# A change to a kernel

A Trainium2 kernel in raw Bass. Each change is traced through the code before it is run; then its result is given, and at the end why.

## The inputs

From the reference program:

~~~python
kernel_name = 'mk_prb_d1_jaxref_r8_c470a9'
~~~

The reference program's inputs, by name, type and shape:

~~~text
L0_attn_x: float32 [16, 512, 128]
L0_attn_Wq: float32 [128, 1024]
L0_attn_Wk: float32 [128, 1024]
L0_attn_Wv: float32 [128, 1024]
L0_attn_Wo: float32 [1024, 128]
L0_attn_bo: float32 [128]
L0_attn_rel_pos_bias: float32 [16, 128]
L0_ffn_wqkv: float32 [2, 128, 1536]
L0_ffn_q_scale: float32 [2, 64]
L0_ffn_k_scale: float32 [2, 64]
L0_ffn_wo: float32 [2, 512, 128]
L0_ffn_ln_g: float32 [2, 128]
L0_ffn_ln_b: float32 [2, 128]
L0_ffn_w1: float32 [2, 128, 682]
L0_ffn_b1: float32 [2, 682]
L0_ffn_w2: float32 [2, 341, 128]
L0_ffn_b2: float32 [2, 128]
~~~

## The kernel

This version passes the check below. Parts that the changes do not touch are left out, as marked.

~~~python
import numpy as np
import concourse.bass as bass
from concourse import mybir
from contextlib import ExitStack
F32 = mybir.dt.float32
F32R = mybir.dt.float32r
ALU = mybir.AluOpType
ACT = mybir.ActivationFunctionType
AX = mybir.AxisListType
P = 128
B, T, D = 16, 512, 128
TT = T // P
NT = B * TT
H, DH = 16, 64
HP = H // 2
HD = H * DH
# ... lines 17 to 19 left out
LN_EPS = 1e-5
FH = 8
FI = FH * DH
FC = FI // P
WIN = 64
HID = 341
CH = [128, 128, 85]
DEPTH = 2
LOFF = [0, 128, 384, 768]
LSZ = 1280
# ... lines 30 to 36 stand in the diff
    return b * per + k
def pair_slots(eng, slot, extra=0):
    for b in range(B):
        for p in range(HP):
            slot(b, p, b % 2)
    for p in range(extra):
        slot(B, p, 0)
def has_scores(b):
    return not isinstance(b, int) or b < B
def has_next(b):
    return not isinstance(b, int) or b < B - 1
def lagging(b, p, par, lag):
    if p >= lag:
        out = (b, p - lag, par)
    elif isinstance(b, int) and b == 0:
        return None
    else:
        out = (b - 1, p - lag + HP, 1 - par)
    return None if isinstance(out[0], int) and out[0] >= B else out
def leading(b, p, par):
    if not has_scores(b) or (p == HP - 1 and not has_next(b)):
# ... lines 58 to 72 stand in the diff
    xf, ident, bank = c["xf"], c["ident"], c["bank"]
    with ExitStack() as ctx:
        def sb(name, shape, dt=F32):
            return ctx.enter_context(nc.sbuf_tensor(name, shape, dt))
        def sem(name):
            return ctx.enter_context(nc.semaphore(name))
        wq_hi, wq_lo = sb("wq_hi", [P, HD], F32R), sb("wq_lo", [P, HD], F32R)
        wk_hi, wk_lo = sb("wk_hi", [P, HD], F32R), sb("wk_lo", [P, HD], F32R)
        wv_hi, wv_lo = sb("wv_hi", [P, HD], F32R), sb("wv_lo", [P, HD], F32R)
        wo = sb("wo_pairs", [P, HP, D])
        bo_b = sb("bo_b", [P, D])
        bias_tab = sb("bias_tab", [P, H, T])
# ... lines 85 to 89 left out
        xb = sb("xb", [P, 2, TT, D])
        yacc = sb("yacc", [P, TT, D])
        xn = sb("xn", [P, TT, D])
        xT_hi, xT_lo = sb("xT_hi", [P, 2, T], F32R), sb("xT_lo", [P, 2, T], F32R)
        q_hi, q_lo = sb("q_hi", [P, 2, T], F32R), sb("q_lo", [P, 2, T], F32R)
        k_hi, k_lo = sb("k_hi", [P, 2, T], F32R), sb("k_lo", [P, 2, T], F32R)
        v = sb("v", [P, TT, HD])
        L = sb("L", [P, RING, 2, LSZ])
        nmax = sb("nmax", [P, RING, 2, TT])
        rsum = sb("rsum", [P, RING, 2, TT])
        rinv = sb("rinv", [P, RING, 2, TT])
        PT = sb("PT", [P, 5, T])
        o = sb("o", [P, 4, T])
        Lf = L[:].rearrange("p r h k -> p (r h k)")
        raw = Lf[:, 0:3 * HD]
# ... lines 105 to 113 stand in the diff
        s_bo = sem("bo_loaded")
        s_rel = sem("rel_loaded")
        s_ext = sem("ext_built")
        s_extd = sem("ext_in_dram")
        s_hank = [sem(f"hankel_loaded{n}") for n in range(4)]
        s_flip = sem("flip_built")
        s_tabp = sem("table_product_done")
        s_tab = sem("bias_tab_near")
        s_far = sem("bias_tab_far")
        s_whi = [sem("wq_hi_out"), sem("wk_hi_out"), sem("wv_hi_out")]
# ... lines 124 to 137 left out
        s_XT, s_XTh, s_XTl = sem("xT_done"), sem("xT_hi_out"), sem("xT_lo_out")
        s_q, s_qh, s_ql = sem("q_done"), sem("q_hi_out"), sem("q_lo_out")
        s_k, s_kh, s_kl = sem("k_done"), sem("k_hi_out"), sem("k_lo_out")
        s_V, s_Ve = sem("v_done"), sem("v_out")
        s_S = [sem("scores_a_done"), sem("scores_b_done")]
        s_L = sem("logits_done")
        s_E = sem("exp_done")
# ... lines 145 to 147 left out
        s_C = {"D": sem("probsT_out_dve"), "A": sem("probsT_out_act")}
        s_PV = [sem("pv_a_done"), sem("pv_b_done")]
        s_O = sem("heads_out")
        s_Y = sem("y_done")
        s_Ya = sem("y_added")
# ... lines 153 to 156 left out
        def copy_fill(eng, copy, engine, tail, k, how=()):
            hb, h, _ = tail
            n = (T, T, T, T, T)[k]
            eng.wait_ge(s_T, at(hb, 5 * HP, 5 * h + k + 1))
            for a in range(2):
                eng.wait_ge(s_PV[a], at(hb, HP, h))
            copy(PT[:, k, 0:n], ps_t[(h + k) % 2][:, 0:n], *how).then_inc(s_C[engine], 1)
        @block.sync
        def _(sp):
            def weight(n, W):
                sp.dma_start(raw[:, n * HD:n * HD + HD], W).then_inc(s_w[n], 16)
            def hankel_rows(n):
                sp.dma_start(hankel[:, 4 * n:4 * n + 4, :],
# ... lines 170 to 181 left out
            sp.dma_start(wo[:], Wo.rearrange("(c p) n -> p c n", p=P)).then_inc(s_wo, 16)
            def turn(b, par):
                if not isinstance(b, int) or b < B - 2:
                    sp.wait_ge(s_Ya, at(b, HP, 2))
                    sp.dma_start(xb[:, par], xv[:, bass.ds(b * TT + 2 * TT, TT), :]).then_inc(s_x[par], 16)
                for half in range(2):
                    sp.wait_ge(s_Ya, at(b, HP, 7 + half))
                    sp.dma_start(ov[:, bass.ds(b * TT + 2 * half, 2), :],
                                 yacc[:, 2 * half:2 * half + 2, :]).then_inc(s_out[half], 16)
            for b in range(B):
                turn(b, b % 2)
            for half in range(2):
                sp.wait_ge(s_out[half], 16 * B)
        @block.gpsimd
        def _(pool):
            nc.gpsimd.memset(ident[:], 0.0).then_inc(s_id0, 1)
            nc.gpsimd.memset(flip, 0.0).then_inc(s_id0, 1)
# ... lines 199 to 202 left out
            nc.gpsimd.affine_select(out=flip, in_=flip, compare_op=ALU.not_equal, fill=1.0, base=1 - P,
# ... lines 204 to 208 left out
            def keep(b, par):
# ... lines 210 to 212 left out
                nc.gpsimd.tensor_tensor(xb[:, par], xb[:, par], bo_b[:].unsqueeze(1).to_broadcast([P, TT, D]),
                                        ALU.add).then_inc(s_xbo, 1)
            def far(n):
                pool.wait_ge(s_tab, n + 1)
                two = bias_tab[:, 2 * n:2 * n + 2, :]
                nc.gpsimd.tensor_copy(two[:, :, 0:T - 2 * P],
                                      two[:, :, T - 2 * P:T - 2 * P + 1].to_broadcast([P, 2, T - 2 * P])).then_inc(s_far, 1)
# ... lines 220 to 228 left out
            def slot(b, p, par):
                if isinstance(b, int) and b == 0 and p < 2:
                    for n in range(3 * p + 2, 3 * p + 5):
                        far(n)
                before = lagging(b, p, par, 1)
                if before is not None:
                    hb, h, _ = before
                    pool.wait_ge(s_R, at(hb, HP, h + 1))
                    pool.sem_inc(s_gate_pool, 1)
                    for a in range(2):
                        for i in range(TT):
                            t = L[:, h % RING, a, LOFF[i]:LOFF[i] + (i + 1) * P]
                            nc.gpsimd.tensor_scalar(t, t, rinv[:, h % RING, a, i:i + 1], 1.0, ALU.mult,
                                                    ALU.mult).then_inc(s_N, 1)
                if p == 2 and has_scores(b) and has_next(b):
                    scale_of(b + 1)
                if p == 4 and has_scores(b) and has_next(b):
                    keep(b + 1, 1 - par)
            pair_slots(pool, slot, 1)
        @block.scalar
        def _(act):
            act.dma_start(ext[:, P:P + NREL], rel).then_inc(s_rel, 16)
            act.dma_start(bo_b[:], bo.partition_broadcast(P)).then_inc(s_bo, 16)
            for n, hi in enumerate((wq_hi, wk_hi)):
                act.wait_ge(s_w[n], 16)
                nc.scalar.activation(hi[:], raw[:, n * HD:n * HD + HD], ACT.Copy).then_inc(s_whi[n], 1)
# ... lines 255 to 261 stand in the diff
                nc.scalar.activation(xT_hi[:, par, :], ps_item[:], ACT.Copy).then_inc(s_XTh, 1)
            def high(lead, s_done, hi, s_high, src=ps_item):
                lb, h, _ = lead
                act.wait_ge(s_done, at(lb, HP, h + 1))
                act.wait_ge(s_S[0], at(lb, 4 * HP, 4 * (h - 1)))
                act.wait_ge(s_S[1], at(lb, 4 * HP, 4 * (h - 1)))
                nc.scalar.activation(hi[:, h % 2, :], src[:], ACT.Copy).then_inc(s_high, 1)
            def value_out(item, src=ps_item):
                vb, n, _ = item
                half, t = divmod(n, TT)
                act.wait_ge(s_V, at(vb, HP, n + 1))
                for a in range(2):
                    act.wait_ge(s_PV[a], at(vb, HP, 4 * half + 4 - HP))
                nc.scalar.activation(v[:, t, half * 512:half * 512 + 512], src[:], ACT.Copy).then_inc(s_Ve, 1)
            xT_high(0, 0)
            high((0, 0, 0), s_q, q_hi, s_qh, ps_q0)
# ... lines 278 to 284 stand in the diff
                lead = leading(b, p, par)
                item = value_item(b, p, par)
# ... lines 287 to 331 stand in the diff
            def gate_dve():
                dve.sem_inc(s_gate_dve, 1)
            def statistics(b, par):
                dve.wait_ge(s_x[par], at(b, 8, 16 - 8 * par) if not isinstance(b, int) else 16 * (b // 2 + 1))
                for t in range(TT):
                    nc.vector.bn_stats(stats[:, t, :], xb[:, par, t, :]).then_inc(s_st, 1)
                dve.wait_ge(s_st, at(b, TT, TT))
                gate_dve()
                for t in range(TT):
                    nc.vector.bn_aggr(mv[:, t, :], stats[:, t, :]).then_inc(s_mv, 1)
# ... lines 342 to 350 left out
            def xT_low(b, par):
                dve.wait_ge(s_XTh, at(b, 1, 1))
                dve.wait_ge(s_S[1], at(b, 4 * HP, -4 * HP))
                nc.vector.tensor_tensor(xT_lo[:, par, :], ps_item[:], xT_hi[:, par, :].bitcast(F32),
                                        ALU.subtract).then_inc(s_XTl, 1)
            def low(lead, s_high, hi, lo, s_low, src=ps_item):
                lb, h, _ = lead
                dve.wait_ge(s_high, at(lb, HP, h + 1))
                nc.vector.tensor_tensor(lo[:, h % 2, :], src[:], hi[:, h % 2, :].bitcast(F32),
                                        ALU.subtract).then_inc(s_low, 1)
# ... lines 361 to 365 left out
            nc.vector.tensor_tensor(wq_lo[:], raw[:, 0:HD], wq_hi[:].bitcast(F32), ALU.subtract).then_inc(s_wlo[0], 1)
            normalise(0, 0)
            dve.wait_ge(s_whi[1], 1)
            nc.vector.tensor_tensor(wk_lo[:], raw[:, HD:2 * HD], wk_hi[:].bitcast(F32), ALU.subtract).then_inc(s_wlo[1], 1)
            xT_low(0, 0)
            low((0, 0, 0), s_qh, q_hi, q_lo, s_ql, ps_q0)
            low((0, 0, 0), s_kh, k_hi, k_lo, s_kl, ps_k0)
            dve.wait_ge(s_wlo[2], 1)
            def slot(b, p, par):
                tail = lagging(b, p, par, LAG)
                lead = leading(b, p, par)
                step = y_step(b, p, par)
# ... lines 378 to 412 stand in the diff
                    dve.wait_ge(s_Y, at(yb, HP, j + 1))
                    if j < 2:
# ... lines 415 to 430 stand in the diff
                    normalise(b + 1, 1 - par)
            pair_slots(dve, slot, 4)
        @block.tensor
        def _(pe):
            def product(out, a, b):
                nc.tensor.matmul(out, a[0], b[0], start=True, stop=False)
                nc.tensor.matmul(out, a[1], b[0], start=False, stop=False)
                return nc.tensor.matmul(out, a[0], b[1], start=False, stop=True)
            def transpose_x(b):
                pe.wait_ge(s_xn, at(b, TT, TT))
                for t in range(TT):
                    last = nc.tensor.transpose(ps_item[:, t * P:t * P + P], xn[:, t, :], ident[:])
                last.then_inc(s_XT, 1)
            def project(lead, hi, lo, s_done, out=ps_item):
                _, h, par = lead
                col = slice(h * P, h * P + P)
# ... lines 447 to 454 stand in the diff
                half, t = divmod(n, TT)
                tok, col = slice(t * P, t * P + P), slice(half * 512, half * 512 + 512)
                product(out[:], (xT_hi[:, par, tok], xT_lo[:, par, tok]),
                        (wv_hi[:, col], wv_lo[:, col])).then_inc(s_V, 1)
            pe.wait_ge(s_id, 1)
            transpose_x(0)
            pe.wait_ge(s_XTl, 1)
            pe.wait_ge(s_wlo[0], 1)
            project((0, 0, 0), wq_hi, wq_lo, s_q, ps_q0)
            pe.wait_ge(s_wlo[1], 1)
            project((0, 0, 0), wk_hi, wk_lo, s_k, ps_k0)
            pe.wait_ge(s_flip, 1)
# ... lines 467 to 473 stand in the diff
                lead = leading(b, p, par)
                item = value_item(b, p, par)
                step = y_step(b, p, par)
                def scores(i):
                    if not has_scores(b):
                        return
# ... lines 480 to 492 stand in the diff
                def transposes(k):
                    if tail is None:
                        return
                    hb, h, _ = tail
                    if k < 2:
                        pe.wait_ge(s_N, at(hb, 8 * HP, 8 * h + 4 * k + 4))
                        free = (hb, h - 1, k + 4)
                    else:
                        free = (hb, h, k - 1)
                    pe.wait_ge(s_C[COPIER[free[2] - 1]], copies(free[0], free[1], COPIER[free[2] - 1], free[2]))
                    if isinstance(hb, int) and (hb, h) == (0, 0) and k == 0:
                        pe.wait_ge(s_tab, H // 2)
                    blocks = ([(0, 0, i) for i in range(4)], [(1, 0, i) for i in range(4)],
                              [(0, 1, 1), (0, 1, 2), (0, 1, 3), (0, 3, 3)], [(1, 1, 1), (1, 1, 2), (1, 1, 3), (1, 3, 3)],
                              [(0, 2, 2), (0, 2, 3), (1, 2, 2), (1, 2, 3)])[k]
                    for n, (a, j, i) in enumerate(blocks):
                        last = nc.tensor.transpose(ps_t[(h + k) % 2][:, n * P:n * P + P],
                                                   L[:, h % RING, a, LOFF[i] + j * P:LOFF[i] + j * P + P], ident[:])
                    last.then_inc(s_T, 1)
                def heads_out():
                    if tail is None:
                        return
# ... lines 515 to 521 stand in the diff
                            pe.wait_ge(s_C[COPIER[f]], copies(hb, h, COPIER[f], f + 1))
                        for a in range(2):
                            fill, off = places[a]
                            head = (2 * h + a) * DH
                            last = nc.tensor.matmul(ps_o[DH * a:DH * a + DH, j * P:T], v[:, j, head:head + DH],
                                                    PT[:, fill, off:off + T - j * P], start=(j == 0), stop=(step_ == 3))
                            if step_ == 3:
                                last.then_inc(s_PV[a], 1)
                def y_share():
                    if step is None:
                        return
                    yb, j, _ = step
# ... lines 534 to 587 stand in the diff
        for t in range(TT):
            slot(b, t)
    for n in range(lag):
        slot(B + n // TT, n % TT)
def tile_back(b, t, lag):
    up, ht = divmod(t - lag, TT)
    hb = b + up if up else b
    if isinstance(hb, int) and not 0 <= hb < B:
        return None
    return hb, ht
def batch_slots(eng, slot, lag):
    for b in range(B + lag):
        slot(b, b % 2)
def batch_back(b, lag):
    if isinstance(b, int) and not 0 <= b - lag < B:
        return None
    return b - lag
def load_shifted(sp, hs, xf, b, t, s_hs):
    x_t = xf[:, bass.ds(b * TT + t, 1), :].squeeze(1)
    half = D // 2
    sp.dma_start(hs[:, t, 0:half], x_t[:, 0:half]).then_inc(s_hs, 16)
    sp.dma_start(hs[1:P, t, half:D], x_t[0:P - 1, half:D]).then_inc(s_hs, 16)
    if t > 0:
        x_p = xf[:, bass.ds(b * TT + t - 1, 1), :].squeeze(1)
        sp.dma_start(hs[0:1, t, half:D], x_p[P - 1:P, half:D]).then_inc(s_hs, 16)
def load_shifted_batch(sp, hs, xf, b, r, s_hs):
    x_b = xf[:, bass.ds(b * TT, TT), :]
    half = D // 2
    sp.dma_start(hs[:, r, :, 0:half], x_b[:, :, 0:half]).then_inc(s_hs, 16)
    sp.dma_start(hs[1:P, r, :, half:D], x_b[0:P - 1, :, half:D]).then_inc(s_hs, 16)
    sp.dma_start(hs[0:1, r, 1:TT, half:D], x_b[P - 1:P, 0:TT - 1, half:D]).then_inc(s_hs, 16)
def shifted_count(t):
    return 48 if t > 0 else 32
def load_attention_weights(eng, c, d, l, s):
    def row(a):
        return a[bass.ds(l, 1), :].to_broadcast([P, DH])
    eng.dma_start(c["wqkv"][:], d["wqkv"][bass.ds(l, 1), :, :].squeeze(0)).then_inc(s, 16)
    eng.dma_start(c["wo4"][:], d["wo"][bass.ds(l, 1), :, :].squeeze(0).rearrange("(c p) n -> p c n", p=P)).then_inc(s, 16)
    eng.dma_start(c["qk_scale"][:, 0, :], row(d["q_scale"])).then_inc(s, 16)
    eng.dma_start(c["qk_scale"][:, 1, :], row(d["k_scale"])).then_inc(s, 16)
def local_attention(nc, c, d, l, w):
    xf, ident, bank, hs, sem = c["xf"], c["ident"], c["bank"], c["hs"], w["attn"]
    ps_q, ps_k, ps_v, ps_s, ps_t, ps_o = bank[0], bank[1], bank[2], bank[3:5], bank[5:7], bank[7]
# ... lines 631 to 633 left out
    L, rmax, nmax, rsum, rinv, PT, OT = (w[n] for n in ("L", "rmax", "nmax", "rsum", "rinv", "PT", "OT"))
# ... lines 635 to 638 left out
    def _(sp):
# ... lines 640 to 652 left out
        def slot(b, t):
            if not isinstance(b, int) or 0 < b < B:
# ... lines 655 to 671 left out
    def _(pool):
# ... lines 673 to 680 left out
        def slot(b, t):
# ... lines 682 to 694 left out
            if three is not None:
                tb, tt = three
                pool.wait_ge(sem["rinv_even"], at(tb, TT, tt + 1))
                a = L[:, tt % 2, 0]
# ... lines 699 to 710 left out
    def _(act):
        def slot(b, t):
# ... lines 713 to 720 left out
            def exps(a, tile):
                if tile is None:
                    return
                ob, ot = tile
                act.wait_ge(sem["nmax"], at(ob, TT, ot + 1))
                act.wait_ge(sem["PT_done"], at(ob, 2 * TT, 2 * (ot - 1)))
                for k in range(FC):
                    nc.scalar.activation(L[:, ot % 2, a, k, :], ps_s[a][:, k * P:k * P + P], ACT.Exp,
                                         bias=nmax[:, ot % 2, a, k:k + 1], scale=rn[:, ot % 2, 2 * k + a:2 * k + a + 1],
                                         accum_out=rsum[:, ot % 2, a, k:k + 1]).then_inc(sem[("exp_even", "exp_odd")[a]], 1)
            def rotated_out(k):
# ... lines 732 to 738 left out
                nc.scalar.activation(dst, ps_t[k][:].rearrange("p (c q) -> p c q", c=FC), ACT.Copy).then_inc(
                    sem[("qT_out", "kT_out")[k]], 1)
            def probs_out(a):
# ... lines 742 to 747 left out
                nc.scalar.activation(PT[:, a].rearrange("p k q -> p (k q)"), ps_t[a][:], ACT.Copy).then_inc(sem[f"PT_out{a}"], 1)
            if now is not None:
                act.wait_ge(sem["hT_done"], at(b, TT, t + 1))
                act.wait_ge(sem["v_done"], at(b, TT, t - 1))
                nc.scalar.activation(hT_hi[:, t % 2, :], ps_q[:, 0:P], ACT.Copy).then_inc(sem["hT_hi"], 1)
            exps(1, three)
# ... lines 754 to 756 left out
            if four is not None:
# ... lines 758 to 761 left out
                nc.scalar.activation(OT[:], ps_o[:].rearrange("p (c q) -> p c q", c=FC), ACT.Copy).then_inc(sem["OT_out"], 1)
            if one is not None:
# ... lines 764 to 767 left out
                nc.scalar.activation(v[:, vt, :], ps_v[:], ACT.Copy).then_inc(sem["v_out"], 1)
# ... lines 769 to 771 left out
            exps(0, two)
        tile_slots(act, slot)
    @block.vector
    def _(dve):
# ... lines 776 to 779 left out
        def slot(b, t):
            now, one, two, three, four, five = (tile_back(b, t, k) for k in range(6))
            def inverse(a, tile):
# ... lines 783 to 786 left out
                nc.vector.reciprocal(rinv[:, tt % 2, a, :], rsum[:, tt % 2, a, :]).then_inc(sem[("rinv_even", "rinv_odd")[a]], 1)
            def table_product(k, n):
# ... lines 789 to 791 left out
                src, name = (ps_q, ps_k)[k], ("q_products", "k_products")[k]
# ... lines 793 to 795 left out
                ins = nc.vector.tensor_tensor(ab[:, it % 2, k, n, :].rearrange("p (h e) -> p h e", h=FH),
                                              src[:].rearrange("p (h e) -> p h e", h=FH),
# ... lines 798 to 809 left out
            def maxima(a):
# ... lines 811 to 814 left out
                if a == 0:
                    dve.wait_ge(sem["nmax"], at(ob, TT, ot))
                nc.vector.tensor_reduce(rmax[:, a, :], ps_s[a][:].rearrange("p (k j) -> p k j", k=FC), AX.X,
# ... lines 818 to 825 left out
            if four is not None:
                tb, tt = four
                dve.wait_ge(sem["rinv_odd"], at(tb, TT, tt + 1))
                a = L[:, tt % 2, 1]
# ... lines 830 to 834 left out
            if three is not None:
# ... lines 836 to 840 left out
                nc.vector.scalar_tensor_tensor(out=nmax[:, ot % 2], in0=rmax[:], scalar=-1.0,
                                               in1=rn[:, ot % 2, 0:FH].rearrange("p (k a) -> p a k", a=2),
                                               op0=ALU.mult, op1=ALU.mult).then_inc(sem["nmax"], 1)
            table_product(0, 1)
            if five is not None:
# ... lines 846 to 848 left out
                nc.vector.tensor_tensor(a, ps_o[:, 0:D], a, ALU.add).then_inc(sem["x_out"], 1)
# ... lines 850 to 866 left out
    def _(pe):
        pe.wait_ge(sem["w_lo"], 1)
        def slot(b, t):
            now, one, two, three, four, five = (tile_back(b, t, k) for k in range(6))
            def project(k, ps, tile):
                ib, it = tile
                col = slice(k * FI, k * FI + FI)
                nc.tensor.matmul(ps[:], hT_hi[:, it % 2, :], w_hi[:, col], start=True, stop=False)
                nc.tensor.matmul(ps[:], hT_lo[:, it % 2, :], w_hi[:, col], start=False, stop=False)
                return nc.tensor.matmul(ps[:], hT_hi[:, it % 2, :], w_lo[:, col], start=False, stop=True)
            def rotated_T(k, tile):
# ... lines 878 to 885 left out
                for n in range(FC):
                    last = nc.tensor.transpose(ps_t[k][:, n * P:n * P + P], qkr[:, ot % 2, k, n * P:n * P + P], ident[:])
                last.then_inc(sem[("qT_done", "kT_done")[k]], 1)
            def scores():
                if three is None:
                    return
                ob, ot = three
                for a in range(2):
                    pe.wait_ge(sem[("exp_even", "exp_odd")[a]], at(ob, FC * TT, FC * ot))
                    nc.tensor.matmul(ps_s[a][:].rearrange("p (k j) -> p k j", k=FC), ident_r[:],
                                     mask[:, min(ot, 1), :].unsqueeze(1).to_broadcast([P, FC, P]), start=True, stop=False,
                                     skip_group_check=True)
                pe.wait_ge(sem["qT_out"], at(ob, TT, ot + 1))
                pe.wait_ge(sem["kT_out"], at(ob, TT, ot + 1))
                pe.sem_inc(w["gate_pe"], 1)
                for k in range(FC):
                    for half in range(2):
                        for a in range(2):
                            r, q, o = slice(DH * a, DH * a + DH), slice(WIN * half, WIN * half + WIN), ot * P + WIN * half
                            last = nc.tensor.matmul(ps_s[a][q, k * P:k * P + P], qT[r, k, q], kT[r, k, o:o + P],
                                                    start=False, stop=(k == FC - 1), skip_group_check=True)
                            if k == FC - 1 and half == 1:
                                last.then_inc(sem[("scores_even", "scores_odd")[a]], 1)
            def probs_T(a):
# ... lines 910 to 915 left out
                for k in range(FC):
                    last = nc.tensor.transpose(ps_t[a][:, k * P:k * P + P], L[:, tt % 2, a, k, :], ident[:])
                last.then_inc(sem["PT_done"], 1)
            def values():
# ... lines 920 to 929 left out
                for k in range(FC):
                    for half in range(2):
                        for a in range(2):
                            head, q = slice((2 * k + a) * DH, (2 * k + a) * DH + DH), slice(WIN * half, WIN * half + WIN)
                            o = k * P + WIN * half
                            last = nc.tensor.matmul(ps_o[DH * a:DH * a + DH, o:o + WIN], (vm, v)[half][:, tt, head],
                                                    PT[:, a, k, q], start=True, stop=True)
                            if k == FC - 1 and half == 1:
                                last.then_inc(sem[("pv_even", "pv_odd")[a]], 1)
            if one is not None:
                ib, it = one
                pe.wait_ge(sem["hT_lo"], at(ib, TT, it + 1))
                project(0, ps_q, one).then_inc(sem["q_done"], 1)
            rotated_T(1, three)
            if one is not None:
                pe.wait_ge(sem["k_squared"], at(ib, TT, it))
                pe.wait_ge(sem["k_products"], at(ib, TT, it))
                project(1, ps_k, one).then_inc(sem["k_done"], 1)
            scores()
            probs_T(0)
            probs_T(1)
            if five is not None:
                xb, xt = five
                pe.wait_ge(sem["OT_out"], at(xb, TT, xt + 1))
                for k in range(FC):
                    last = nc.tensor.matmul(ps_o[:, 0:D], OT[:, k, :], c["wo4"][:, k, :], start=(k == 0), stop=(k == FC - 1))
                last.then_inc(sem["wo_done"], 1)
            if one is not None:
                pe.wait_ge(sem["v_out"], at(ib, TT, it))
                project(2, ps_v, one).then_inc(sem["v_done"], 1)
# ... lines 960 to 969 left out
def gated_mlp(nc, c, d, l, w):
    xf, ident, bank, sem = c["xf"], c["ident"], c["bank"], w["mlp"]
    ps_g, ps_a, ps_t, ps_y = bank[0:3], bank[3:6], bank[6], bank[7]
# ... lines 973 to 978 left out
    def _(sp):
        load_attention_weights(sp, c, d, 1 - l, sem["weights"])
        def slot(b, r):
            if isinstance(b, int) and (b < 2 or b >= B):
# ... lines 983 to 1011 left out
    def _(act):
        def slot(b, r):
            one, two = batch_back(b, 1), batch_back(b, 2)
            def gelu(j):
# ... lines 1016 to 1020 left out
                nc.scalar.activation(G[0:n, j, :], ps_g[j][0:n, :], ACT.Gelu, bias=c["b1"][0:n, 3 + j:4 + j]).then_inc(sem["gelu"], 1)
            gelu(0)
            if one is not None:
                act.wait_ge(sem["T_done"], at(one, 1, 1))
                act.wait_ge(sem["hT_lo"], at(one, 1, 0))
                nc.scalar.activation(hT[:], ps_t[:], ACT.Identity, scale=c["ln"][:, 0:1], bias=c["ln"][:, 1:2]).then_inc(sem["hT_out"], 1)
                act.wait_ge(sem["ga_done"], at(one, 6, -6))
                nc.scalar.activation(hT_hi[:, 1 - r, :], ps_t[:], ACT.Identity, scale=c["ln"][:, 0:1],
                                     bias=c["ln"][:, 1:2]).then_inc(sem["hT_hi"], 1)
# ... lines 1030 to 1033 left out
    def _(dve):
        def gate():
            dve.sem_inc(w["gate_dve"], 1)
        def slot(b, r):
# ... lines 1038 to 1055 left out
            if now is not None:
                dve.wait_ge(sem[f"hs{r}"], at(b, 24, 48 - 24 * r) if not isinstance(b, int) else 48 * (b // 2 + 1))
# ... lines 1058 to 1066 left out
            if three is not None:
                dve.wait_ge(sem["y_done"], at(three, 1, 1))
                a = xf[:, bass.ds(three * TT, TT), :]
                nc.vector.tensor_tensor(a, ps_y[:].rearrange("p (t d) -> p t d", d=D), a, ALU.add).then_inc(sem["x_out"], 1)
# ... lines 1071 to 1074 left out
    def _(pe):
        def slot(b, r):
# ... lines 1077 to 1086 left out
            def second(tiles):
                for t in tiles:
                    for j in range(3):
                        n = CH[j] + (1 if j == 2 else 0)
                        last = nc.tensor.matmul(ps_y[:, t * D:t * D + D], Hh[0:n, 1 - r, j, t * P:t * P + P], c["w2"][0:n, j, :],
                                                start=(j == 0), stop=(j == 2))
                return last
# ... lines 1094 to 1102 left out
            if one is not None:
                pe.wait_ge(sem["hn"], at(one, TT, TT))
                pe.wait_ge(sem["hT_hi"], at(one, 1, 0))
                for t in range(TT):
                    last = nc.tensor.transpose(ps_t[:, t * P:t * P + P], hn[:, t, :], ident[:])
                last.then_inc(sem["T_done"], 1)
# ... lines 1109 to 1116 left out
ATTN_SEMS = ["hs0", "hs1", "hs2", "hs3", "weights", "tab", "w_hi", "w_lo", "hT_done", "hT_hi", "hT_lo", "q_done", "k_done", "v_done",
             "v_out", "q_squared", "k_squared", "ssum", "ssq", "rn", "q_products", "k_products", "q_rotated", "k_rotated", "kr", "qT_done", "qT_out", "kT_done",
             "kT_out", "scores_even", "scores_odd", "rmax", "nmax", "exp_even", "exp_odd", "rinv_even", "rinv_odd", "probs_even", "probs_odd",
# ... lines 1120 to 1122 left out
def transformer(nc, c, d):
    with ExitStack() as ctx:
# ... lines 1125 to 1128 left out
        c["hs"] = sb("hs", [P, TT, D])
        c["wqkv"] = sb("wqkv", [P, 3 * FI])
        c["wo4"] = sb("wo4", [P, FC, D])
        c["qk_scale"] = sb("qk_scale", [P, 2, DH])
        c["w1"] = sb("w1", [P, 2 * HID])
        c["w2"] = sb("w2", [P, 3, D])
        c["b1"] = sb("b1", [P, 6])
        c["ln"] = sb("ln", [P, 2])
        acc = sb("acc", [P, NT, D])
# ... lines 1138 to 1143 left out
        sb("qT", [P, FC, P]), sb("kT", [P, FC, WIN + T]), sb("v", [P, TT, FI]), sb("vm", [P, TT, FI])
        sb("L", [P, 2, 2, FC, P]), sb("rmax", [P, 2, FC])
        for n in ("nmax", "rsum", "rinv"):
# ... lines 1147 to 1149 left out
        sb("hn", [P, TT, D]), sb("mT", [P, T]), sb("Hh", [P, 2, 3, T])
        w["mT_hi"], w["mT_lo"] = (w[n][:, 0:2 * T].rearrange("p (r t) -> p r t", r=2) for n in ("w_hi", "w_lo"))
        w["G"] = w["ab"][:].rearrange("p r x n f -> p (r x n) f")[:, 0:3, :]
        sb("hs2", [P, 2, TT, D])
        sb("w1_hi", [P, 2 * HID], F32R), sb("w1_lo", [P, 2 * HID], F32R)
        w["attn"] = {n: ctx.enter_context(nc.semaphore("attn_" + n)) for n in ATTN_SEMS}
        w["mlp"] = {n: ctx.enter_context(nc.semaphore("mlp_" + n)) for n in MLP_SEMS}
# ... lines 1157 to 1224 left out
def rope_constants():
    f = np.float32
    half = np.arange(0, DH, 2, dtype=f)
    inv_freq = f(1.0) / np.power(f(10000.0), half / f(DH))
    t = np.arange(T, dtype=f)
    ang = t[:, None] * inv_freq[None, :].astype(f)
    base = (half + f(0.4 * DH)) / f(1.4 * DH)
    power = (t - T // 2) / f(WIN // 2)
    scale = np.power(base[None, :], power[:, None])
    cos, sin = np.cos(ang), np.sin(ang)
    both = lambda a, b: np.concatenate([a, b], axis=1).astype(f)
    s8 = scale * f(8.0)
    return np.stack([both(cos * s8, cos * s8), both(sin * s8, -sin * s8),
                     both(cos / scale, cos / scale), both(sin / scale, -sin / scale)], axis=1)
def program(nc, x, Wq, Wk, Wv, Wo, bo, rel, wqkv, q_scale, k_scale, wo, ln_g, ln_b, w1, b1, w2, b2, rope, out, ext_dram):
    with ExitStack() as ctx:
        c = {"xf": ctx.enter_context(nc.sbuf_tensor("xf", [P, NT, D], F32)),
             "ident": ctx.enter_context(nc.sbuf_tensor("ident", [P, P], F32)),
             "bank": [ctx.enter_context(nc.psum_tensor(f"bank{i}", [P, 512], F32)) for i in range(8)]}
        d = {"wqkv": wqkv, "q_scale": q_scale, "k_scale": k_scale, "wo": wo, "ln_g": ln_g, "ln_b": ln_b,
# ... lines 1245 to 1269 left out
~~~

## The check

Each version is built for the chip and then run in the instruction-level simulator with its race detector on. The run must end, and the outputs must be finite and agree with the reference within bounds. A version can fail by a data race, a semaphore race, a deadlock, NaN or inf, wrong values, a read of memory that it has not written, or a refusal by the build. The simulator fills memory that was never written with NaN and refuses most reads of bytes that still belong to an earlier tile.

## Change 1, to the kernel above

~~~diff
--- before.py
+++ after.py
@@ -30,7 +30,8 @@
 POFF = [0, 512, 896, 1152]
 RING = 4
 LAG = 2
-COPIER = "DADAD"
+COPIER = "DADAA"
+TAKEN = ((1, 0), (1, 1), (0, 1), (2, 1), (2, 0), (3, 0), (0, 0), (3, 1))
 def at(b, per, k):
     if isinstance(b, int):
         return max(per * b + k, 0)
@@ -58,15 +59,17 @@
         return None
     return (b, p + 1, par) if p < HP - 1 else (b + 1, 0, 1 - par)
 def value_item(b, p, par):
-    if p >= 5:
-        return (b + 1, p - 5, 1 - par) if has_scores(b) and has_next(b) else None
-    return (b, p + 3, par) if has_scores(b) else None
+    if p >= 6:
+        return (b + 1, p - 6, 1 - par) if has_scores(b) and has_next(b) else None
+    return (b, p + 2, par) if has_scores(b) else None
 def y_step(b, p, par):
     if p >= 4:
         return (b, p - 4, par) if has_scores(b) else None
     if isinstance(b, int) and b == 0:
         return None
     return (b - 1, p + 4, 1 - par)
+def taken(b, p, i, a):
+    return at(b, 8 * HP, 8 * p + TAKEN.index((i, a)) + 1)
 def copies(b, p, engine, upto):
     return at(b, HP * COPIER.count(engine), COPIER.count(engine) * p + COPIER[:upto].count(engine))
 def causal_attention(nc, c, x, Wq, Wk, Wv, Wo, bo, rel, out, ext_dram):
@@ -105,9 +108,9 @@
         hankel = Lf[:, 6144:6144 + H * 2 * P].rearrange("p (h c) -> p h c", h=H)
         ext = PT[0:H, 0, 0:EXT]
         flip = o[:, 0, 0:P]
-        ps_s = (bank[0:2], bank[2:4])
         ps_t, ps_o, ps_item = bank[4:6], bank[6], bank[7]
-        ps_q0, ps_k0, ps_v0, ps_flip = bank[0], bank[1], (bank[2], bank[3], bank[7]), bank[4:7]
+        ps_s = [(bank[2 * a][:, 0:P], (ps_o, ps_item)[a][:, 0:2 * P], bank[2 * a][:, P:T], bank[2 * a + 1][:]) for a in range(2)]
+        ps_q0, ps_k0, ps_v0, ps_flip = bank[0], bank[1], bank[2:4], bank[4:6]
         s_x = [sem("x_loaded_even"), sem("x_loaded_odd")]
         s_w = [sem("wq_loaded"), sem("wk_loaded"), sem("wv_loaded")]
         s_wo = sem("wo_loaded")
@@ -255,7 +258,7 @@
             def table_out(n):
                 act.wait_ge(s_tabp, n + 1)
                 nc.scalar.activation(bias_tab[:, 2 * n:2 * n + 2, T - 2 * P:T],
-                                     ps_flip[n % 3][:].rearrange("p (h c) -> p h c", h=2), ACT.Copy).then_inc(s_tab, 1)
+                                     ps_flip[n % 2][:].rearrange("p (h c) -> p h c", h=2), ACT.Copy).then_inc(s_tab, 1)
             def xT_high(b, par):
                 act.wait_ge(s_XT, at(b, 1, 1))
                 act.wait_ge(s_S[1], at(b, 4 * HP, -4 * HP))
@@ -278,7 +281,7 @@
             high((0, 0, 0), s_k, k_hi, s_kh, ps_k0)
             for n in range(2):
                 table_out(n)
-            for n in range(3):
+            for n in range(2):
                 value_out((0, n, 0), ps_v0[n])
             def slot(b, p, par):
                 tail = lagging(b, p, par, LAG)
@@ -287,45 +290,45 @@
                 def fills(k):
                     if tail is not None:
                         copy_fill(act, nc.scalar.activation, "A", tail, k, (ACT.Copy,))
-                def exps(i, a):
-                    if not has_scores(b):
+                def exps(i, a, pair=(b, p)):
+                    if pair is None or not has_scores(pair[0]):
                         return
-                    act.wait_ge(s_L, at(b, 8 * HP, 8 * p + 2 * i + a + 1))
-                    t = L[:, p % RING, a, LOFF[i]:LOFF[i] + (i + 1) * P]
-                    nc.scalar.activation(t, t, ACT.Exp, bias=nmax[:, p % RING, a, i:i + 1], scale=-1.0,
-                                         accum_out=rsum[:, p % RING, a, i:i + 1]).then_inc(s_E, 1)
-                first = isinstance(b, int) and b == 0 and p < 2
+                    eb, ep = pair[:2]
+                    act.wait_ge(s_L, taken(eb, ep, i, a))
+                    t = L[:, ep % RING, a, LOFF[i]:LOFF[i] + (i + 1) * P]
+                    nc.scalar.activation(t, t, ACT.Exp, bias=nmax[:, ep % RING, a, i:i + 1], scale=-1.0,
+                                         accum_out=rsum[:, ep % RING, a, i:i + 1]).then_inc(s_E, 1)
+                first = b == 0 and p < 2
+                exps(3, 1, lagging(b, p, par, 1))
                 if first:
                     table_out(3 * p + 2)
+                exps(1, 1)
+                if lead is not None:
+                    high(lead, s_q, q_hi, s_qh, ps_o)
                 fills(1)
-                exps(0, 0)
-                if lead is not None:
-                    high(lead, s_q, q_hi, s_qh)
+                exps(2, 1)
+                if item is not None:
+                    value_out(item)
                 exps(0, 1)
-                exps(1, 0)
                 if first:
                     table_out(3 * p + 3)
                     table_out(3 * p + 4)
                 fills(3)
-                exps(1, 1)
+                if p == 4 and has_scores(b) and has_next(b):
+                    xT_high(b + 1, 1 - par)
                 exps(2, 0)
-                if COPIER[4] == "A":
-                    fills(4)
+                fills(4)
+                exps(0, 0)
                 if lead is not None:
                     high(lead, s_k, k_hi, s_kh)
-                exps(2, 1)
                 exps(3, 0)
-                exps(3, 1)
+                exps(1, 0)
                 if tail is not None:
                     hb, h, _ = tail
                     for a in range(2):
                         act.wait_ge(s_PV[a], at(hb, HP, h + 1))
                     act.wait_ge(s_Y, at(b, HP, p - 4))
                     nc.scalar.activation(o[:, h % 4, :], ps_o[:], ACT.Copy).then_inc(s_O, 1)
-                if item is not None:
-                    value_out(item)
-                if p == 4 and has_scores(b) and has_next(b):
-                    xT_high(b + 1, 1 - par)
             pair_slots(act, slot, 4)
         @block.vector
         def _(dve):
@@ -378,35 +381,35 @@
                 def logits(i, a):
                     if not has_scores(b):
                         return
-                    dve.wait_ge(s_S[a], at(b, 4 * HP, 4 * p + i + 1))
-                    if i == 0:
+                    dve.wait_ge(s_S[a], at(b, 4 * HP, 4 * p + (2, 3, 2, 4)[i]))
+                    if (i, a) == TAKEN[0]:
                         dve.wait_ge(s_T, at(b, 5 * HP, 5 * (p - RING + 1)))
-                        if isinstance(b, int) and b == 0:
+                        if b == 0:
                             dve.wait_ge(s_far, p + 1)
                     gate_dve()
                     nc.vector.tensor_tensor_reduce(
-                        out=L[:, p % RING, a, LOFF[i]:LOFF[i] + (i + 1) * P], in0=ps_s[a][i % 2][:, 0:(i + 1) * P],
+                        out=L[:, p % RING, a, LOFF[i]:LOFF[i] + (i + 1) * P], in0=ps_s[a][i],
                         in1=bias_tab[:, 2 * p + a, T - (i + 1) * P:T], scale=-1.0 / DH, scalar=3.0e38,
                         op0=ALU.add, op1=ALU.min, accum_out=nmax[:, p % RING, a, i:i + 1]).then_inc(s_L, 1)
                 def fills(k):
                     if tail is not None:
                         copy_fill(dve, nc.vector.tensor_copy, "D", tail, k)
+                logits(1, 0)
                 before = lagging(b, p, par, 1)
                 if before is not None:
                     hb, h, _ = before
                     dve.wait_ge(s_E, at(hb, 8 * HP, 8 * h + 8))
                     nc.vector.reciprocal(rinv[:, h % RING].rearrange("p a i -> p (a i)"),
                                          rsum[:, h % RING].rearrange("p a i -> p (a i)")).then_inc(s_R, 1)
-                logits(0, 0)
+                logits(1, 1)
+                fills(0)
                 logits(0, 1)
-                fills(0)
-                logits(1, 0)
-                logits(1, 1)
+                logits(2, 1)
+                if lead is not None:
+                    low(lead, s_qh, q_hi, q_lo, s_ql, ps_o)
                 fills(2)
-                if lead is not None:
-                    low(lead, s_qh, q_hi, q_lo, s_ql)
                 logits(2, 0)
-                logits(2, 1)
+                logits(3, 0)
                 if step is not None:
                     yb, j, ypar = step
                     half = slice(2 * (j % 2), 2 * (j % 2) + 2)
@@ -415,16 +418,14 @@
                         dve.wait_ge(s_xbo, at(yb, 1, 1))
                         dve.wait_ge(s_out[j % 2], at(yb, 16, 0))
                     src = xb[:, ypar, half, :] if j < 2 else yacc[:, half, :]
-                    nc.vector.tensor_tensor(yacc[:, half, :], ps_item[:, 0:2 * D].rearrange("p (t d) -> p t d", d=D), src,
+                    nc.vector.tensor_tensor(yacc[:, half, :], ps_o[:, 0:2 * D].rearrange("p (t d) -> p t d", d=D), src,
                                             ALU.add).then_inc(s_Ya, 1)
-                logits(3, 0)
-                if COPIER[4] == "D":
-                    fills(4)
+                if p == 4 and has_scores(b) and has_next(b):
+                    xT_low(b + 1, 1 - par)
+                logits(0, 0)
                 if lead is not None:
                     low(lead, s_kh, k_hi, k_lo, s_kl)
                 logits(3, 1)
-                if p == 4 and has_scores(b) and has_next(b):
-                    xT_low(b + 1, 1 - par)
                 if p == 2 and has_scores(b) and has_next(b):
                     statistics(b + 1, 1 - par)
                 if p == 3 and has_scores(b) and has_next(b):
@@ -447,8 +448,8 @@
                 product(out[:], (hi[:, col], lo[:, col]), (xT_hi[:, par, :], xT_lo[:, par, :])).then_inc(s_done, 1)
             def flip_rows(n):
                 pe.wait_ge(s_hank[n // 2], 16)
-                pe.wait_ge(s_tab, max(n - 2, 0))
-                nc.tensor.matmul(ps_flip[n % 3][:], flip, hankel[:, 2 * n:2 * n + 2, :].rearrange("p h c -> p (h c)"),
+                pe.wait_ge(s_tab, max(n - 1, 0))
+                nc.tensor.matmul(ps_flip[n % 2][:], flip, hankel[:, 2 * n:2 * n + 2, :].rearrange("p h c -> p (h c)"),
                                  start=True, stop=True).then_inc(s_tabp, 1)
             def values_of(item, out=ps_item):
                 _, n, par = item
@@ -467,7 +468,7 @@
             for n in range(2):
                 flip_rows(n)
             pe.wait_ge(s_wlo[2], 1)
-            for n in range(3):
+            for n in range(2):
                 values_of((0, n, 0), ps_v0[n])
             def slot(b, p, par):
                 tail = lagging(b, p, par, LAG)
@@ -480,13 +481,17 @@
                     if i == 0:
                         pe.wait_ge(s_ql, at(b, HP, p + 1))
                         pe.wait_ge(s_kl, at(b, HP, p + 1))
-                    pe.wait_ge(s_L, at(b, 8 * HP, 8 * p + 2 * i - 2))
+                        pe.wait_ge(s_L, at(b, 8 * HP, 8 * p - 1))
+                    elif i == 1:
+                        pe.wait_ge(s_O, at(b, HP, p - 2))
+                    elif i == 3:
+                        pe.wait_ge(s_L, at(b, 8 * HP, 8 * p))
                     r, tok, keys = p % 2, slice(i * P, i * P + P), slice(0, (i + 1) * P)
                     last = [None, None]
                     for n, (kk, qq) in enumerate(((k_hi, q_hi), (k_lo, q_hi), (k_hi, q_lo))):
                         for a in range(2):
                             row = slice(DH * a, DH * a + DH)
-                            last[a] = nc.tensor.matmul(ps_s[a][i % 2][:, keys], qq[row, r, tok], kk[row, r, keys],
+                            last[a] = nc.tensor.matmul(ps_s[a][i], qq[row, r, tok], kk[row, r, keys],
                                                        start=(n == 0), stop=(n == 2))
                     for a in range(2):
                         last[a].then_inc(s_S[a], 1)
@@ -515,7 +520,10 @@
                     hb, h, _ = tail
                     if h % 4 == 0:
                         pe.wait_ge(s_Ve, at(hb, HP, 4 if h == 0 else 8))
-                    pe.wait_ge(s_O, at(hb, HP, h))
+                    if step is not None:
+                        pe.wait_ge(s_Ya, at(step[0], HP, step[1] + 1))
+                    else:
+                        pe.wait_ge(s_ql, at(b, HP, p + 2))
                     for step_, (j, places) in enumerate(((0, ((0, 0), (1, 0))), (1, ((2, 0), (3, 0))),
                                                          (3, ((2, 384), (3, 384))), (2, ((4, 0), (4, 256))))):
                         for f in {0: (0, 1), 1: (2, 3), 3: (), 2: (4,)}[j]:
@@ -534,54 +542,55 @@
                     g = j // 2
                     if isinstance(yb, int) and (yb, j) == (0, 0):
                         pe.wait_ge(s_wo, 16)
-                    pe.wait_ge(s_O, at(yb, HP, 2 * g + 2))
+                    pe.wait_ge(s_O, min(at(b, HP, p - 2), HP * B))
+                    if lead is not None:
+                        pe.wait_ge(s_ql, at(b, HP, p + 2))
+                    elif has_scores(b):
+                        pe.wait_ge(s_L, taken(b, p, 1, 0))
+                    else:
+                        pe.wait_ge(s_Ya, at(b, HP, p - 4))
                     for u in range(2):
                         t = 2 * (j % 2) + u
                         for w in range(2):
                             pr = 2 * g + w
-                            last = nc.tensor.matmul(ps_item[:, u * D:u * D + D], o[:, pr % 4, t * P:t * P + P], wo[:, pr, :],
+                            last = nc.tensor.matmul(ps_o[:, u * D:u * D + D], o[:, pr % 4, t * P:t * P + P], wo[:, pr, :],
                                                     start=(w == 0), stop=(w == 1))
                     last.then_inc(s_Y, 1)
-                first = isinstance(b, int) and b == 0 and p < 2
-                if isinstance(b, int) and (b, p) == (0, 0):
-                    pe.wait_ge(s_Ve, 3)
+                if (b, p) == (0, 0):
+                    pe.wait_ge(s_Ve, 2)
                 scores(0)
+                scores(2)
                 scores(1)
-                if first:
+                scores(3)
+                if b == 0 and p < 2:
                     for n in range(3 * p + 2, 3 * p + 5):
                         flip_rows(n)
                 transposes(0)
+                if lead is not None:
+                    pe.wait_ge(s_L, taken(b, p, 1, 0))
+                    project(lead, wq_hi, wq_lo, s_q, ps_o)
                 transposes(1)
-                if lead is not None:
-                    if not has_next(b) and p > 5:
-                        pe.wait_ge(s_Ya, at(b, HP, p - 4))
-                    else:
-                        pe.wait_ge(s_Ve, at(b, HP, p + 3))
-                    if p == 5:
-                        pe.wait_ge(s_XTl, at(b, 1, 2) if has_next(b) else at(b, 1, 1))
-                    project(lead, wq_hi, wq_lo, s_q)
                 transposes(2)
+                if item is not None:
+                    pe.wait_ge(s_L, taken(b, p, 1, 1))
+                    if p == 6:
+                        pe.wait_ge(s_XTl, at(b, 1, 2))
+                    values_of(item)
                 transposes(3)
-                scores(2)
-                scores(3)
-                if lead is not None:
-                    pe.wait_ge(s_ql, at(b, HP, p + 2))
-                elif step is not None:
-                    pe.wait_ge(s_Ya, at(b, HP, p - 4))
+                if p == 4 and has_scores(b) and has_next(b):
+                    pe.wait_ge(s_Ve, at(b, HP, p + 3))
+                    transpose_x(b + 1)
                 y_share()
                 transposes(4)
                 if lead is not None:
-                    if step is not None:
-                        pe.wait_ge(s_Ya, at(b, HP, p - 3))
+                    if p == 4 and has_next(b):
+                        pe.wait_ge(s_XTl, at(b, 1, 2))
+                    elif item is not None:
+                        pe.wait_ge(s_Ve, at(b, HP, p + 3))
+                    else:
+                        pe.wait_ge(s_L, taken(b, p, 1, 1))
                     project(lead, wk_hi, wk_lo, s_k)
                 heads_out()
-                if item is not None:
-                    if lead is not None:
-                        pe.wait_ge(s_kl, at(b, HP, p + 2))
-                    values_of(item)
-                if p == 4 and has_scores(b) and has_next(b):
-                    pe.wait_ge(s_Ve, at(b, HP, p + 4))
-                    transpose_x(b + 1)
             pair_slots(pe, slot, 4)
 def tile_slots(eng, slot, lag=TT + 1):
     for b in range(B):
~~~

### Trace

1. Inventory.
- `COPIER` becomes "DADAA" and `TAKEN` is new. `value_item` moves from p+3 to p+2. `taken()` indexes s_L.
- `ps_s` is remapped per a: i=0 to bank 2a cols 0:128, i=1 to ps_o (bank 6) or ps_item (bank 7) cols 0:256, i=2 to bank 2a cols 128:512, i=3 to bank 2a+1. `ps_v0` = banks 2,3 and `ps_flip` = banks 4,5.
- ACT: `n % 2` flips, two initial values, a new exp order with `exps(3, 1)` one slot late, q from ps_o, earlier value_out and xT_high.
- DVE: logits order and s_S thresholds (2,3,2,4), q low and the y add from ps_o, xT_low moved.
- PE: flip wait n-1, two initial values, new scores waits, heads_out and y_share waits, new slot order.

2. Shapes. `ps_s[a][i]` has widths 128, 256, 384, 512, equal to `keys` and to (i+1)*P. Each stays in one bank. The DVE operation has one PSUM input and bias_tab in SBUF, so it is legal. No buffer grows.

3. Does `TAKEN` match DVE? DVE issues (1,0),(1,1),(0,1),(2,1),(2,0),(3,0),(0,0),(3,1), exactly the tuple. PE issues scores 0,2,1,3, making s_S 4p+1..4p+4. Tile 0 waits 2, tile 1 waits 3, tile 2 waits 2, tile 3 waits 4. Tile 0 is not read until scores(2) has also finished in its bank, so DVE never reads bank 0 or 2 while PE writes it.

4. Can scores(0) and scores(2) sharing a bank spoil each other? The first group has issued its stop before the second starts. The Trainium skill's PSUM page says a first matmul clears bits, not data, so columns 0:128 survive. The a=0 and a=1 row tiles always target different banks (0/2, 6/7, 1/3), which respects the row-tile collision rule.

5. Reuse of banks 0 to 3. `s_L >= 8p - 1` covers everything before the last (3,1), including (0,0), seventh, and both tile 2 reads. scores(3) waits 8p, covering (3,1). In slot (0,0), s_ql and s_kl at 1 release banks 0,1, and `s_Ve, 2` releases banks 2,3.

6. Bank 6 through a slot: scores(1,a0); DVE read; q projection after `taken(b, p, 1, 0)`; ACT high, then DVE low; y_share after `s_ql` p+2; DVE add; heads_out after `s_Ya` step+1; ACT copy giving s_O.
   Next scores(1) waits s_O at 8b+p-2. Slot p-1 handles tail p-3, so its copy brings exactly 8b+p-2. In slots (0,2),(0,3), step is None and heads_out waits s_ql p+2, the last bank 6 reader.
   At (15,7), lead is None: y_share waits taken(1,0). At (16,3), s_O is capped at 128 and s_Ya is 127, the add of (16,2). Each handoff has its wait.

7. Bank 7: scores(1,a1); values after taken(1,1); ACT read; at p=4, transpose_x after s_Ve 8b+7; k projection after `s_XTl` b+2, or s_Ve p+3, or taken(1,1) when item is None (15,6); high, low; next scores waits s_kl p+1.
   s_Ve after slot (b,p): two initial plus p+1 gives 8b+p+3. The initial x transpose was drained through `pe.wait_ge(s_XTl, 1)`.

8. Banks 4,5. Flip n waits s_tab n-1, meaning the table_out of n-2 is done. Slot 0: flip 4 needs s_tab 3, given by table_out(2), placed on ACT before any wait on s_L of that slot. Slot 1: flip 7 needs 6, from table_out(5), behind exps(3,1) of pair 0, which DVE finished in slot 0. Transposes of pair 0 begin in slot 2 after s_tab 8.
   Transpose k=0 reuses the bank of the previous k=3 (fill 3, A, upto 4). k=1 reuses that of k=4 (upto 5, A, three per pair). The later ones wait for fill k-2. ACT runs fills 1,3,4 in order, so its counts match.

9. Values. Slots p=0..5 give n=2..7; p=6,7 give n=0,1 of the next batch. Heads h=0 in slot 2 needs s_Ve 4: n=3 comes in slot 1. Heads h=4 in slot 6 needs 8: n=7 comes in slot 5. Overwriting v half 0 in slot (b,6) waits PV 8b+4, pair 3, done in slot 5. Half 1 at (b,2) waits 8b, pair 7, done in (b,1).
   xT for the next batch is first read by k or q only at p=7 and by values at p=6, after `s_XTl` b+2. The old p==5 wait is replaced. Overwriting xT waits for all scores of b-1, whose values ended at (b-1,5), earlier on PE.

10. o buffer. y_share at p=4 needs pairs 0,1: s_O 2, given by p-2. At p=6 it needs 4, given 4. At (b+1,0) it needs 8b+6, given 8b+6; at (b+1,2) it needs and gets 8b+8. The min at (16,3) avoids an impossible 129. ACT overwriting o keeps `s_Y` p-4: pair 4 at p=6 needs s_Y 8b+2, exactly that.

11. Late exp. `exps(3, 1, lagging(...,1))` takes pair[:2], so a three-tuple works. At (0,0) it is None and at (16,0) it is (15,7). ACT's eight exps of pair h end there, so `s_E >= 8h+8` for the reciprocal is exact. L slot reuse is waited at logits(1,0), now the first write, through s_T 5(p-3).
    Hankel lies in L columns 6144 and up, touched first at pair 2; DVE waits on scores of slot 2, issued after flip 7. The flip matrix in o[:,0] is overwritten only in slot 2.

12. Deadlock walk of slot 4 of a middle batch.
    PE: scores; T0; q (L1); T1; T2 (DVE fill 0, after T0); values (L2); T3 (ACT fill 1, after q high and T1); transpose_x (Ve); y_share (s_ql); T4 (DVE fill 2, after low q); k (XTl); heads_out (Ya).
    DVE: after low q, fill 2, two logits, the add (s_Y), xT_low (XTh), (0,0), low k, (3,1). ACT's xT_high needs only T3 and the x transpose; its high k follows exp(0,0), which DVE provides before low k. ACT's final copy needs heads_out. No edge returns.
    Slots 0 and 1 have no tail. Slot 0's k waits Ve 3, given by value_out before table_out(3).
    At (15,7) and in the four extra slots the absent stages carry no waits; y steps run to (16,3).

13. Same-engine dependencies. yacc accumulates two slots apart; s_Ya reaches PE's heads_out, then s_O, then scores(1), whose s_S DVE waits on, so the write is ordered. q_hi reuse keeps s_S 4(h-1), and q_lo follows through s_high. The waits inside normalise, keep and scale_of are left out; their slots are unchanged.

14. Weighing. No fault followed. The riskiest new access is scores(1) writing banks 6 and 7, closed by `pe.wait_ge(s_O, at(b, HP, p - 2))` and the s_kl wait in scores(0). The residual risk lies in unseen lines and tight orderings. The forecast is that this version should pass.

Verdict before the run: it passes the check (chance of passing: 88 in 100).

### Result

The version passed the check. It also gave the right result on a Trainium2 chip.

## Why change 1 passed

A near version deadlocked:

~~~text
DeadlockException: Deadlock detected!
simulate(): machine quiescent with 22 timeline(s) still parked — deadlock:
  The program has branches, so an instruction said to be still to come may never run.
  Core 0: PE is stuck at I-24399 (Matmult, kernel.py:554): heads_out (Sem159) is 128 and must be >= 129. Everything found on this core that adds to it has run; ACT I-7271 (Activation, kernel.py:331) is the last in program order.
[cut]
~~~

From that version to this one:

~~~diff
--- before.py
+++ after.py
@@ -543,9 +543,11 @@
                     if isinstance(yb, int) and (yb, j) == (0, 0):
                         pe.wait_ge(s_wo, 16)
-                    pe.wait_ge(s_O, at(b, HP, p - 2))
+                    pe.wait_ge(s_O, min(at(b, HP, p - 2), HP * B))
                     if lead is not None:
                         pe.wait_ge(s_ql, at(b, HP, p + 2))
                     elif has_scores(b):
                         pe.wait_ge(s_L, taken(b, p, 1, 0))
+                    else:
+                        pe.wait_ge(s_Ya, at(b, HP, p - 4))
                     for u in range(2):
                         t = 2 * (j % 2) + u
~~~

The drain slots are where it could most easily have broken. `pair_slots` runs four extra slots with b = 16. There y_share's `at(b, HP, p - 2)` asks for 126, 127, 128 and 129. ACT increments `s_O` once per pair, 16 × 8 = 128 in all, the last in slot (16,1). The near version deadlocked on this: its message has `heads_out` at 128, needing 129, with everything that adds to it already run. That fits y_share in slot (16,3). `min(at(b, HP, p - 2), HP * B)` caps the wait at 128, which still covers the last two pairs that the matmuls read.

The added `else` has separate work. With no lead and no scores, nothing else in y_share at (16,3) orders its write of bank 6 after DVE's add of (16,2). `at(16, 8, -1)` = 127 is exactly that add. Dropping only the `else` would likely give a race there (not run; the near version stopped at the `s_O` wait).

In earlier slots bank 6 is handed on by `taken(b, p, 1, 0)`, `s_ql`, `s_Ya` and `s_O`. The deciding rule comes from the code and is confirmed by the message: a wait may not exceed the increments that will ever arrive.

The trace in hindsight. Step 10 decided it: "The min at (16,3) avoids an impossible 129" is the fault of the near version, and step 6 supplies the matching 127.

Step 13 is false for the drain: "then s_O, then scores(1)". scores returns at once for b = 16. There the yacc order comes from y_share's `s_Ya` wait, then `s_Y`.

Step 12 says xT_high "needs only T3 and the x transpose". It also waits for `s_S[1]` at 32b, for the batch before, already met.

Step 6's "Each handoff has its wait" leaves out the handoffs from slots 0 and 1 to the next slot, where the `s_ql` wait in scores(0) frees bank 6.

Step 13 rested on left-out lines for normalise and scale_of. The pass settles that doubt for the simulator and that one chip run.

To carry over. When a wait's count is computed from the slot number and the loop has drain slots, evaluate it in each drain slot against the total increments, and check which wait still guards a reused PSUM bank once the usual stages are absent.
